# A change to a kernel

A Trainium2 kernel in raw Bass. Each change is traced through the code before it is run; then its result is given, and at the end why.

## The inputs

The reference program's inputs, by name, type and shape:

~~~text
x: float32 [6250, 256]
src: int32 [100000]
dst: int32 [100000]
edge_attr_20: float32 [100000, 20]
L0_gnn_Wf1: float32 [20, 256]
L0_gnn_bf1: float32 [256]
L0_gnn_Wf2: float32 [256, 256]
L0_gnn_bf2: float32 [256]
L0_gnn_Wu1: float32 [256, 256]
L0_gnn_bu1: float32 [256]
L0_gnn_Wu2: float32 [256, 256]
L0_gnn_bu2: float32 [256]
L0_gnn_gamma: float32 [256]
L0_gnn_beta: float32 [256]
L0_mix_Wqkv: float32 [256, 768]
L0_mix_Wproj: float32 [256, 256]
L0_mix_bproj: float32 [256]
L0_mix_ln_g: float32 [256]
L0_mix_ln_b: float32 [256]
L0_mix_Wg1: float32 [256, 64]
L0_mix_bg1: float32 [64]
L0_mix_Wg2: float32 [64, 256]
L0_mix_bg2: float32 [256]
L0_ffn_W_fx: float32 [256, 512]
L0_ffn_b_fx: float32 [512]
L0_ffn_W_x: float32 [256, 512]
L0_ffn_b_x: float32 [512]
L0_ffn_W_slice: float32 [64, 64]
L0_ffn_b_slice: float32 [64]
L0_ffn_W_q: float32 [64, 64]
L0_ffn_W_k: float32 [64, 64]
L0_ffn_W_v: float32 [64, 64]
L0_ffn_W_out: float32 [512, 256]
L0_ffn_b_out: float32 [256]
L0_ffn_temperature: float32 [1, 8, 1, 1]
~~~

## The kernel

This version passes the check below. Parts that the changes do not touch are left out, as marked.

~~~python
from contextlib import ExitStack
import concourse.bass as bass
from concourse import mybir
from concourse.alu_op_type import AluOpType as ALU
F32 = mybir.dt.float32
F32R = mybir.dt.float32r
I32 = mybir.dt.int32
ACT = mybir.ActivationFunctionType
X = mybir.AxisListType.X
ds = bass.ds
P = 128
NODES, C = 6250, 256
CB = C // P
NT = -(-NODES // P)
TAIL = NODES - (NT - 1) * P
NPAD = NT * P
GT = 7
NG = NT // GT
GC = GT * P
HC = GC // 2
# ... lines 21 to 24 left out
EPAD = NCH * EC
TRASH = NODES
PAD_SRC = NODES + P
# ... lines 28 to 30 left out
WINDOWED = 2
# ... lines 32 to 34 left out
FH, FD, FG = 8, 64, 64
HG = FH * FG
HGB = HG // P
EPS = 1e-5
BIAS_ROWS = 33
# ... lines 40 to 54 left out
def combine_moments(nc, dve, m, t0, n, step, base):
# ... lines 56 to 59 left out
    nc.vector.tensor_tensor(d, half(1), half(4), ALU.subtract).then_inc(step, 1)
# ... lines 61 to 69 left out
def clear_table(eng, g, k):
    flat = g.sums_dram[k].rearrange("(p r) c -> p (r c)", p=P)
    width = g.zeros.shape[1]
    for n in range(CLEARS):
        eng.dma_start(flat[:, n * width:(n + 1) * width], g.zeros).then_inc(g.table_clear[k], 16)
def first_layernorm(nc, sem, sb, g):
# ... lines 76 to 91 left out
    weights_in = sem("a_weights_in")
# ... lines 93 to 97 left out
    with nc.Block() as block:
        @block.sync
        def _(sp):
            for k, (t0, n) in enumerate(parts[:-1]):
                sp.dma_start(x[:, t0:t0 + n, :], split_rows(g.x_dram, t0, n)).then_inc(x_in[k], 16)
            sp.wait_ge(tail_clear, 1)
            sp.dma_start(x[0:TAIL, NT - 1, :], g.x_dram[(NT - 1) * P:NODES, :]).then_inc(x_in[last], 16)
            for k, (t0, n) in enumerate(parts):
                sp.wait_ge(xn_ready, t0 + n)
                sp.dma_start(split_rows(g.xn_dram, t0, n), xn[:, t0:t0 + n, :]).then_inc(xn_out, 16)
            sp.wait_ge(xn_out, 16 * len(parts))
        @block.gpsimd
        def _(pool):
            nc.gpsimd.memset(g.zeros, 0.0).then_inc(zero_ready, 1)
            nc.gpsimd.memset(g.ident[:], 0.0).then_inc(filled, 1)
            nc.gpsimd.memset(g.earlier[:], 1.0).then_inc(filled, 1)
            pool.wait_ge(filled, 2)
            nc.gpsimd.affine_select(out=g.ident[:], in_=g.ident[:], compare_op=ALU.not_equal, fill=1.0,
                                    base=0, pattern=[[-1, P]], channel_multiplier=1)
            nc.gpsimd.affine_select(out=g.earlier[:], in_=g.earlier[:], compare_op=ALU.is_gt, fill=0.0,
                                    base=0, pattern=[[-1, P]], channel_multiplier=1)
            nc.gpsimd.iota(g.trash_i[:], pattern=[[0, 1]], base=TRASH, channel_multiplier=1)
        @block.scalar
        def _(act):
            with nc.allow_non_contiguous_dma(reason="bias columns: a few hundred elements"):
                for t, src in g.weights:
                    act.dma_start(t[:], src).then_inc(weights_in, 16)
            act.wait_ge(bias_clear, len(g.biases))
            for whole, _, row in g.biases:
                for k in (0, BIAS_ROWS - 1):
                    act.dma_start(whole[k:k + 1, :], row).then_inc(bias_in, 16)
            act.wait_ge(zero_ready, 1)
            clear_table(act, g, 0)
            for k in range(len(parts)):
                t0, n = parts[k]
                act.wait_ge(var_ready, k + 1)
                nc.scalar.activation(m.rstd[:, t0:t0 + n], m.rstd[:, t0:t0 + n], ACT.Sqrt).then_inc(std_ready, 1)
            act.wait_ge(weights_in, 16 * len(g.weights))
        @block.vector
        def _(dve):
            nc.vector.memset(x[:, NT - 1, :], 0.0).then_inc(tail_clear, 1)
            for whole, _, _ in g.biases:
                nc.vector.memset(whole[:], 0.0).then_inc(bias_clear, 1)
            nc.vector.memset(ones_f[:], 1.0).then_inc(ones_filled, 1)
            dve.wait_ge(ones_filled, 1)
            nc.vector.tensor_copy(g.ones2[:], ones_f[:])
            def gather_stats(k):
                t0, n = parts[k]
                dve.wait_ge(x_in[k], 16)
                for t in range(t0, t0 + n):
                    nc.vector.bn_stats(m.raw[:, t, :], x[:, t, :]).then_inc(stats, 1)
                dve.wait_ge(stats, t0 + n)
                combine_moments(nc, dve, m, t0, n, step, MOMENT_STEPS * k)
                dve.wait_ge(step, MOMENT_STEPS * (k + 1))
                dve.sem_inc(var_ready, 1)
            def normalise(k):
                t0, n = parts[k]
                dve.wait_ge(std_ready, k + 1)
                nc.vector.reciprocal(m.rstd[:, t0:t0 + n], m.rstd[:, t0:t0 + n]).then_inc(rstd_ready, 1)
                dve.wait_ge(rstd_ready, k + 1)
                for t in range(t0, t0 + n):
                    nc.vector.tensor_scalar(xn[:, t, :], x[:, t, :], m.mean[:, t:t + 1],
                                            m.rstd[:, t:t + 1], ALU.subtract, ALU.mult).then_inc(xn_ready, 1)
            for k in range(len(parts)):
                gather_stats(k)
                if k:
                    normalise(k - 1)
            normalise(last)
            dve.wait_ge(bias_in, 32 * len(g.biases))
            for k, (whole, halves, _) in enumerate(g.biases):
                low = slice(BIAS_ROWS - 1, BIAS_ROWS)
                nc.vector.tensor_copy(halves[:], whole[:]).then_inc(halved, 1)
                dve.wait_ge(halved, k + 1)
                nc.vector.tensor_tensor(halves[low, :], whole[low, :], halves[low, :].bitcast(F32), ALU.subtract)
# ... lines 172 to 197 left out
    g.wu1 = sb("wu1", [P, CB, C], F32)
    g.wu2 = sb("wu2", [P, CB, C], F32)
    g.bu1 = sb("bu1", [P, CB], F32)
# ... lines 201 to 229 left out
def messages_and_attention(nc, sem, sb, g):
    HE = EC // 2
# ... lines 232 to 247 left out
    spread = sb("spread", [P, WINDOWED, P], F32)
# ... lines 249 to 252 left out
    hidT = sb("hidT", [P, 2, CB, HE], F32)
# ... lines 254 to 266 left out
    hps = [g.ps[0], g.ps[1]]
# ... lines 268 to 278 left out
    hid_made = sem("e_hid_made")
    hid_ready = sem("e_hid_ready")
# ... lines 281 to 352 left out
    with nc.Block() as block:
        @block.sync
        def _(sp):
# ... lines 356 to 389 left out
            def gram(s, slot):
                if slot == 0:
                    if is_first(s):
                        sp.wait_ge(t_made, T_SCORES + 4 * NG)
# ... lines 394 to 408 left out
            def output(s, slot):
# ... lines 410 to 416 left out
                if slot == 12 and not (isinstance(s, int) and s == NG - 1):
# ... lines 418 to 426 left out
            store_res(NG - 1)
            sp.wait_ge(res_out, 16 * NG)
        @block.gpsimd
        def _(pool):
# ... lines 431 to 492 left out
        @block.tensor
        def _(pe):
            T = nc.tensor
            def hidden(i, p, h):
                c = 2 * i + p
                pe.wait_ge(attr_ready, 2 * c + h + 1)
                for f in range(CB):
                    if not (is_first(c) and h == 0):
                        pe.wait_ge(hid_ready, 2 * (2 * c + h) - 1 + f)
                    mm = T.matmul(hps[f][:], wf1_parts[:, ds(f * P, P)], attr_parts[:, h, :], start=True, stop=True)
                mm.then_inc(hid_made, 1)
            def filt(i, p, j):
                c = 2 * i + p
                h = j // 2
                if j % 2 == 0:
                    pe.wait_ge(hid_ready, 4 * c + 2 * h + 2)
                if not (is_first(c) and j < 2):
                    pe.wait_ge(msg_ready, PAIRS * c + j - 1)
                for t in range(2):
                    out = fps[j % 2][:, ds(t * C, C)]
                    T.matmul(out, g.ones2[:], g.bf2[:], start=True, stop=False)
                    for f in range(CB):
                        mm = T.matmul(out, hidT[:, h, f, ds((2 * (j % 2) + t) * P, P)], g.wf2[:, f, :],
                                      start=False, stop=f == CB - 1)
                mm.then_inc(filt_made, 1)
            def merge(i, p, j):
# ... lines 519 to 528 left out
                for t in range(2):
                    for k, half in enumerate((msg_high, msg_low)):
# ... lines 531 to 533 left out
            def spread_rows(c):
# ... lines 535 to 538 left out
                for k in range(WINDOWED):
                    mm = T.matmul(sps[:, ds(k * C, C)], spread[:, k, :], window[:, k, :], start=True, stop=True)
# ... lines 541 to 566 left out
            def k_product(s, j):
                h, f = j // CB, j % CB
                for b in range(CB):
                    mm = T.matmul(bankK[:, 0:HC], g.wqkv[:, b, ds(C + f * P, P)],
                                  g.xT[:, b, ds(s * GC + h * HC, HC)], start=b == 0, stop=b == CB - 1)
                mm.then_inc(k_made, 1)
            def scores(s, slot):
                if slot < 4:
# ... lines 575 to 577 left out
                    tiles = pair_tiles(slot)
                    turn_rows(bankT, xn[:, tiles[0]:tiles[-1] + 1, :], len(tiles)).then_inc(t_made, 1)
# ... lines 580 to 584 left out
                if isinstance(s, int) and s == NG - 1 and slot == 10:
# ... lines 586 to 590 left out
            def gram(s, slot):
# ... lines 592 to 603 left out
                if GRAM_SLOT < slot <= GRAM_SLOT + GT:
                    t = slot - GRAM_SLOT - 1
                    if t == 0:
                        pe.wait_ge(stage_in, 16 * (NG + s + 1))
                    pe.wait_ge(node_ready, GT * s + t + 1)
                    rows = rows_of(s * GT + t)
                    for b in range(CB):
                        mm = T.matmul(bankG[:, ds(b * C, C)], xn[0:rows, t, ds(b * P, P)], e_node[0:rows, t % 2, :],
                                      start=is_first(s) and t == 0 and b == 0,
                                      stop=isinstance(s, int) and s == NG - 1 and t == GT - 1 and b == CB - 1,
# ... lines 614 to 631 left out
            def output(s, slot):
# ... lines 633 to 642 left out
                if 5 <= slot < 7:
# ... lines 644 to 646 left out
                    for b in range(CB):
                        mm = T.matmul(bankK[0:GH, 0:HC], g.wg1f[:, b, :], turnedT[:, b, ds(h * HC, HC)],
                                      start=b == 0, stop=b == CB - 1)
                    mm.then_inc(k_made, 1)
                if 7 <= slot < 11:
# ... lines 652 to 654 left out
                    T.matmul(bankK[:, 0:HC], g.wg2[:, ds(f * P, P)], hid[:, ds(h * HC, HC)],
                             start=True, stop=True).then_inc(k_made, 1)
                if 8 <= slot < 12:
# ... lines 658 to 660 left out
                    for b in range(CB):
                        mm = T.matmul(bankT[:, 0:HC], g.wqm[:, b, ds(f * P, P)],
                                      g.xT[:, b, ds(s * GC + h * HC, HC)], start=b == 0, stop=b == CB - 1)
                    mm.then_inc(t_made, 1)
                if slot >= 12:
# ... lines 666 to 668 left out
                    for n, t in enumerate(pair_tiles(k)):
# ... lines 670 to 687 left out
        @block.scalar
        def _(act):
            A = nc.scalar
            def silu(i, p, h):
                c = 2 * i + p
                act.wait_ge(hid_made, 2 * c + h + 1)
                if not is_first(c):
                    act.wait_ge(filt_made, PAIRS * (c - 1) + 2 * h + 2)
                for f in range(CB):
                    A.activation(hidT[:, h, f, :], hps[f][:], ACT.Silu, bias=g.bf1[:, f:f + 1]).then_inc(hid_ready, 1)
            def copy_sums(i, p, j):
                c = 2 * i + p
                act.wait_ge(sum_made, PAIRS * c + j + 1)
                if not is_first(i):
                    for k in range(TABLES):
                        act.wait_ge(added[k], 16 * PER * (c - 1))
                A.activation(summed[p][:, ds(2 * j, 2), :], sps[:].rearrange("p (t c) -> p t c", c=C),
                             ACT.Copy).then_inc(sum_ready, 1)
            def high_attr(i, p, h):
                c = 2 * i + p
                act.wait_ge(attr_in[h], 48 * (c + 1))
                if not is_first(c):
                    act.wait_ge(hid_made, 2 * (c - 1) + h + 1)
                A.activation(attr_parts[:, h, :], attr[:, h, :], ACT.Copy).then_inc(attr_rounded, 1)
            def high_half(i, p, j):
                c = 2 * i + p
                act.wait_ge(msg_ready, PAIRS * c + j + 1)
                A.activation(msg_high[:, j % 2, :, :], msg[:, j % 2, :, :], ACT.Copy).then_inc(high_ready, 1)
            def copy_rows(c, p):
# ... lines 717 to 719 left out
                A.activation(gathered[p][:, ds(ET - WINDOWED, WINDOWED), :],
                             sps[:].rearrange("p (t c) -> p t c", c=C), ACT.Copy).then_inc(spread_out, 1)
            def chunk(i, p, last, work):
                if not is_first(2 * i + p):
                    copy_sums(i + p - 1, 1 - p, 3)
# ... lines 725 to 728 left out
                copy_sums(i, p, 0)
# ... lines 730 to 733 left out
                copy_sums(i, p, 1)
# ... lines 735 to 740 left out
                copy_sums(i, p, 2)
# ... lines 742 to 745 left out
            def copy_turned(dst, c0, n):
                A.activation(dst[:, :, ds(c0, n * P)].rearrange("p f (t n) -> p f t n", n=P),
                             bankT[:, 0:n * C].rearrange("p (t f n) -> p f t n", f=CB, n=P),
                             ACT.Copy).then_inc(t_free, 1)
            def scores(s, slot):
                if slot < 4:
                    act.wait_ge(t_made, T_SCORES + 4 * s + slot + 1)
                    copy_turned(g.xT, s * GC + slot * 2 * P, len(pair_tiles(slot)))
                if isinstance(s, int) and s == NG - 1 and slot == 14:
                    act.wait_ge(var_ready, 1)
                    A.activation(m.rstd[:], m.rstd[:], ACT.Sqrt).then_inc(std_ready, 1)
            def gram(s, slot):
                if slot in EXP_SLOTS:
                    j = EXP_SLOTS.index(slot)
                    h, f = j // CB, j % CB
                    n = tail_cols(s, h) if isinstance(s, int) and s == NG - 1 else HC
# ... lines 762 to 765 left out
                    A.activation(turnedT[:, f, ds(h * HC, n)], bankK[:, 0:n], ACT.Exp, bias=g.neg_k_max[:, f:f + 1],
                                 accum_out=g.k_sum[:, f, ds(2 * s + h, 1)]).then_inc(k_free, 1)
            def output(s, slot):
# ... lines 769 to 774 left out
                if 5 <= slot < 7:
                    h = slot - 5
                    act.wait_ge(k_made, k0 + h + 1)
                    A.activation(hid[:, ds(h * HC, HC)], bankK[0:GH, 0:HC], ACT.Gelu,
                                 bias=g.bg1f[:, 0:1]).then_inc(k_free, 1)
                if 7 <= slot < 11:
# ... lines 781 to 783 left out
                    A.activation(gate[:, f, ds(h * HC, HC)], bankK[:, 0:HC], ACT.Sigmoid,
                                 bias=g.bg2[:, f:f + 1]).then_inc(k_free, 1)
# ... lines 786 to 800 left out
            copy_sums(NCH // 2 - 1, 1, 3)
        @block.vector
        def _(dve):
            V = nc.vector
            def low_attr(i, p, h):
                c = 2 * i + p
                dve.wait_ge(attr_rounded, 2 * c + h + 1)
                V.tensor_tensor(attr_parts[64:SPAN, h, :], attr[64:SPAN, h, :],
                                attr_parts[64:SPAN, h, :].bitcast(F32), ALU.subtract).then_inc(attr_ready, 1)
# ... lines 810 to 814 left out
            def indicate(c):
# ... lines 816 to 818 left out
                for k in range(WINDOWED):
                    op = V.tensor_scalar(spread[:, k, :], dst_row[:, ds(k * P, P)],
                                         window_row[:, ds(WINDOWED * c + k, 1)], None, ALU.is_equal)
                op.then_inc(spread_ready, 1)
            def low_half(i, p, j):
                c = 2 * i + p
                dve.wait_ge(high_ready, PAIRS * c + j + 1)
                V.tensor_tensor(msg_low[:, j % 2, :, :], msg[:, j % 2, :, :], msg_high[:, j % 2, :, :].bitcast(F32),
                                ALU.subtract).then_inc(low_ready, 1)
# ... lines 828 to 883 left out
            def scores(s, slot):
# ... lines 885 to 889 left out
                if 5 <= slot < 9:
                    j = slot - 5
                    h, f = j // CB, j % CB
                    n = tail_cols(s, h) if isinstance(s, int) and s == NG - 1 else HC
                    dve.wait_ge(k_made, K_SCORES + 4 * s + j + 1)
                    V.tensor_reduce(g.k_max[:, f, ds(2 * s + h, 1)], bankK[:, 0:n], X, ALU.max).then_inc(k_free, 1)
                if not (isinstance(s, int) and s == NG - 1):
                    return
                if slot == 9:
                    dve.wait_ge(k_free, 1 + 4 * NG)
# ... lines 900 to 951 left out
            def output(s, slot):
# ... lines 953 to 957 left out
                if slot < 4:
                    if slot == 0:
                        dve.wait_ge(stage_in, 16 * (2 * NG + s + 1))
                    before = t0 + slot - 1 if slot >= 2 else t0 - T_OUT_PER + slot + 3
                    dve.wait_ge(t_made, before)
                    for n, t in enumerate(pair_tiles(slot)):
                        op = V.tensor_scalar(xhat[:, slot % 2, n, :], xn[:, t, :], m.mean[:, ds(s * GT + t, 1)],
                                             m.rstd[:, ds(s * GT + t, 1)], ALU.subtract, ALU.mult)
                    op.then_inc(xhat_ready, 1)
                if 4 <= slot < 8:
                    k = slot - 4
                    if k == 0:
                        dve.wait_ge(x_in, 16 * (s + 1) + (16 if isinstance(s, int) and s == NG - 1 else 0))
                    tiles = pair_tiles(k)
                    here = slice(tiles[0], tiles[-1] + 1)
                    V.tensor_tensor(res[:, here, :], res[:, here, :], xn[:, here, :], ALU.add).then_inc(presum_ready, 1)
                if 8 <= slot < 12:
# ... lines 975 to 978 left out
                    cols = gate[:, f, ds(h * HC, HC)]
                    V.tensor_tensor(cols, bankT[:, 0:HC], cols, ALU.mult).then_inc(t_free, 1)
                if slot >= 12:
                    k = slot - 12
                    tiles = pair_tiles(k)
                    here = slice(tiles[0], tiles[-1] + 1)
                    dve.wait_ge(presum_ready, 4 * s + k + 1)
                    dve.wait_ge(k_made, k0 + 6 + k + 1)
                    V.tensor_tensor(res[:, here, :], bankK[:, 0:len(tiles) * C].rearrange("p (t c) -> p t c", c=C),
# ... lines 988 to 1002 left out
            V.tensor_scalar(to_trash[:], src_f[:], trash_f[:, 0:1], -1.0, ALU.subtract, ALU.mult).then_inc(cols_ready, 1)
# ... lines 1004 to 1011 left out
            V.tensor_tensor(extremes[:, 1, :], extremes[:, 1, :], extremes[:, 0, :], ALU.subtract).then_inc(win_step, 1)
# ... lines 1013 to 1015 left out
            V.tensor_tensor(wf1_parts[32:64, :], wf1_raw[32:64, :], wf1_parts[32:64, :].bitcast(F32),
                            ALU.subtract).then_inc(wf1_ready, 1)
# ... lines 1018 to 1021 left out
            V.tensor_reduce(widest[:], ends_all[0:1, 1, :], X, ALU.max).then_inc(win_step, 1)
            V.tensor_scalar(window_row[:], ends_all[:, 0, :], trash_f[:, 0:1], float(-TRASH), ALU.add,
                            ALU.add).then_inc(win_step, 1)
            dve.wait_ge(win_step, 8)
            V.tensor_scalar(wide_i[:], widest[:], float(P), None, ALU.is_ge).then_inc(win_step, 1)
            for t in range(ET):
                equal(0, 0, t)
            indicate(0)
            out_rows(0, 0)
            along(dve, chunk, scores, gram, output)
def update_nodes(nc, sem, sb, g):
    w = g.w
    wx_t = sb("wx_t", [FD, FH, C], F32)
    w_slice = sb("w_slice", [FD, FG], F32)
    b_x = sb("b_x", [FD, FH], F32)
    b_slice = sb("b_slice", [1, FG], F32)
# ... lines 1038 to 1046 stand in the diff
    row_stats = sem("u_row_stats")
    step = sem("u_step")
    root = sem("u_root")
    slice_in = sem("u_slice_in")
    m = g.mom
    parts_in = [sem(f"u_parts_in{p}") for p in range(2)]
    weights = update_weights(sb, g)
    weights_in = sem("u_weights_in")
    res_in = sem("u_res_in")
    agg_ready = sem("u_agg_ready")
    turned = sem("u_turned")
    turn_copied = sem("u_turn_copied")
    hid_made = sem("u_hid_made")
    hid_ready = sem("u_hid_ready")
    h_made = sem("u_h_made")
    h_ready = sem("u_h_ready")
    stats = sem("u_stats")
    chain = sem("u_chain")
    norm_ready = sem("u_norm_ready")
# ... lines 1066 to 1079 stand in the diff
    bps = [g.ps[6], g.ps[7]]
    FOLD_BIAS = 7
    heads = lambda ap: ap.rearrange("p (h n) -> p h n", h=FH)
    wide = lambda ap, n: ap.unsqueeze(2).to_broadcast([n, FH, FG])
    with nc.Block() as block:
        @block.sync
        def _(sp):
# ... lines 1087 to 1124 stand in the diff
                    nc.tensor.matmul(g.ps[b][:, ds(h * FG, FG)], wx_t[:, h, ds(b * P, P)], w_slice[:],
                                     start=True, stop=True)
            for h in range(FH):
                mm = nc.tensor.matmul(g.ps[2][0:1, ds(h * FG, FG)], b_x[:, h:h + 1], w_slice[:], start=True, stop=True)
            mm.then_inc(folded, 1)
            pe.wait_ge(fold, FOLD_BIAS)
            nc.tensor.matmul(g.ps[3][0:BIAS_ROWS, :], ends[:], bias[:], start=True, stop=True).then_inc(folded, 1)
            for s in range(NG):
                pe.wait_ge(norm_ready, CB * (s + 1))
                for k in range(4):
                    if 4 * s + k >= 2:
                        pe.wait_ge(back_ready, 4 * s + k - 1)
                    for t in range(2 * k, min(2 * k + 2, GT)):
                        for f in range(CB):
                            mm = nc.tensor.transpose(bps[k % 2][:, ds((t % 2 * CB + f) * P, P)],
                                                     hT[:, f, ds(s * GC + t * P, P)], g.ident[:])
                    mm.then_inc(back_made, 1)
        @block.scalar
        def _(act):
            with nc.allow_non_contiguous_dma(reason="bias columns: a few hundred elements"):
                for t, src in weights:
                    act.dma_start(t[:], src).then_inc(weights_in, 16)
                act.dma_start(wx_t[:], w["ffn_W_xT"]).then_inc(slice_in, 16)
                act.dma_start(w_slice[:], w["ffn_W_slice"]).then_inc(slice_in, 16)
                act.dma_start(b_x[:], w["ffn_b_x"].rearrange("(h d) -> d h", h=FH)).then_inc(slice_in, 16)
# ... lines 1150 to 1172 stand in the diff
            for s in range(NG):
                for f in range(CB):
                    cols = hT[:, f, ds(s * GC, GC)]
                    nc.scalar.activation(cols, cols, ACT.Identity, bias=shift[:, f:f + 1],
# ... lines 1177 to 1184 stand in the diff
                nc.vector.tensor_tensor(heads(bias[:]), heads(g.ps[2][0:1, :]),
                                        b_slice[:].unsqueeze(1).to_broadcast([1, FH, FG]), ALU.add).then_inc(fold, 1)
                dve.wait_ge(fold, 6)
                nc.vector.tensor_tensor(heads(bias[:]), heads(bias[:]), wide(inv_temp[0:1, :], 1),
                                        ALU.mult).then_inc(fold, 1)
                for b in range(CB):
# ... lines 1191 to 1203 stand in the diff
                                        ALU.subtract)
            def gather_sums(s):
                dve.wait_ge(parts_in[s % 2], 32 * (s // 2 + 1))
                a, b = part[s % 2]
# ... lines 1208 to 1213 stand in the diff
                nc.vector.memset(ends[:, k:k + 1], 1.0).then_inc(fold, 1)
            dve.wait_ge(slice_in, 80)
            nc.vector.tensor_scalar(temp[:], temp[:], 0.1, 5.0, ALU.max, ALU.min).then_inc(fold, 1)
            dve.wait_ge(fold, 4)
            nc.vector.reciprocal(inv_temp[:], temp[:]).then_inc(fold, 1)
# ... lines 1219 to 1224 stand in the diff
                    nc.vector.tensor_scalar(hT[:, f, ds(s * GC + h * HC, HC)], hps[f][:, 0:HC],
                                            g.bu2[:, f:f + 1], None, ALU.add).then_inc(h_ready, 1)
                    dve.wait_ge(h_ready, 4 * s + j + 1)
                    n = HC if s < NG - 1 else tail_cols(s, h)
                    nc.vector.bn_stats(raw[:, f, 2 * s + h, :],
                                       hT[:, f, ds(s * GC + h * HC, n)]).then_inc(stats, 1)
            dve.wait_ge(stats, 4 * NG)
            for f in range(CB):
                nc.vector.bn_aggr(mv[:, f, :], raw[:, f, :, :]).then_inc(chain, 1)
            dve.wait_ge(chain, 2)
            nc.vector.tensor_scalar(sd[:], mv[:, :, 1], EPS, None, ALU.add).then_inc(chain, 1)
            fold_slices()
            dve.wait_ge(chain, 4)
            nc.vector.reciprocal(sd[:], sd[:]).then_inc(chain, 1)
            dve.wait_ge(chain, 5)
# ... lines 1240 to 1243 left out
            nc.vector.tensor_tensor(shift[:], g.beta[:], shift[:], ALU.subtract).then_inc(chain, 1)
            dve.wait_ge(res_in, 16)
            for s in range(NG):
# ... lines 1247 to 1259 left out
def slice_tokens(nc, sem, sb, g):
# ... lines 1261 to 1284 left out
    ex = [sb(f"ex_{p}", [P, HG], F32) for p in range(RING)]
    wh = [sb(f"wh_{p}", [P, HG], F32R) for p in range(2)]
    wl = [sb(f"wl_{p}", [P, HG], F32R) for p in range(2)]
# ... lines 1288 to 1310 left out
    with nc.Block() as block:
        @block.tensor
        def _(pe):
# ... lines 1314 to 1320 left out
            def logits(t, r):
                bank = lps[r % 2][:]
# ... lines 1323 to 1325 left out
                nc.tensor.matmul(bank, g.ones2[:], g.logit_bias[:], start=True, stop=False)
                for b in range(CB):
                    for x, y in ((xTh, g.logit_high), (xTh, g.logit_low), (xTl, g.logit_high)):
                        mm = nc.tensor.matmul(bank, x[r % 2][:, b, :], y[:, b, :], start=False,
                                              stop=b == CB - 1 and x is xTl)
# ... lines 1331 to 1338 left out
            def tokens(t, r):
# ... lines 1340 to 1342 left out
                for x, y in ((wh, x2h), (wh, x2l), (wl, x2h)):
                    if x is wl:
                        pe.wait_ge(w_low, 2 * t + 2)
                    for q in range(HGB):
                        mm = nc.tensor.matmul(acc[q][:, 0:XW], x[r % 2][0:rows, ds(q * P, P)], y[r % 2][0:rows, :],
                                              start=is_known(t, 1) and x is wh and y is x2h,
                                              stop=isinstance(t, int) and t == NT - 1 and x is wl)
# ... lines 1350 to 1363 left out
        @block.scalar
        def _(act):
            A = nc.scalar
            def copy_xT(t, r):
                act.wait_ge(turned, t + 1)
                A.activation(xTh[r % 2][:], blocks(tps[:, 0:C]), ACT.Copy).then_inc(xT_high, 1)
            def expo(t, r):
                act.wait_ge(shifted, t + 1)
                A.activation(ex[r][:], ex[r][:], ACT.Exp).then_inc(exp_ready, 1)
            def copy_w(t):
                act.wait_ge(w_turned, t + 1)
                A.activation(g.wT[:, :, ds(t * P, P)], wps[:].rearrange("p (q n) -> p q n", q=HGB),
                             ACT.Copy).then_inc(wT_ready, 1)
            def round_both(t, r):
                act.wait_ge(x2_ready, t + 1)
                if isinstance(t, int) and t == NT - 1:
                    act.wait_ge(tok_made, t - 1)
                A.activation(x2h[r % 2][:], x2[r][:], ACT.Copy).then_inc(x_high, 1)
                act.wait_ge(w_ready, t + 1)
                for k in range(2):
                    cols = ds(k * HG // 2, HG // 2)
                    A.activation(wh[r % 2][:, cols], ex[r][:, cols], ACT.Copy).then_inc(w_high, 1)
            def step(t, r):
                if not is_known(t, LAG):
                    copy_w(t - LAG)
                if exists(t + 1):
                    copy_xT(t + 1, (r + 1) % RING)
                expo(t, r)
                if not is_known(t, 1):
                    round_both(t - 1, (r - 1) % RING)
            copy_xT(0, 0)
            over_tiles(act, step)
            round_both(NT - 1, (NT - 1) % RING)
            for t in range(NT - LAG, NT):
                copy_w(t)
        @block.gpsimd
        def _(pool):
            G = nc.gpsimd
            def low_halves(t, r):
                pool.wait_ge(x_high, t + 1)
                G.tensor_tensor(x2l[r % 2][:], x2[r][:], x2h[r % 2][:].bitcast(F32), ALU.subtract).then_inc(x_low, 1)
                for k in range(2):
                    cols = ds(k * HG // 2, HG // 2)
                    pool.wait_ge(w_high, 2 * t + k + 1)
                    G.tensor_tensor(wl[r % 2][:, cols], ex[r][:, cols], wh[r % 2][:, cols].bitcast(F32),
                                    ALU.subtract).then_inc(w_low, 1)
            def step(t, r):
                if not is_known(t, 1):
                    low_halves(t - 1, (r - 1) % RING)
            over_tiles(pool, step)
            low_halves(NT - 1, (NT - 1) % RING)
        @block.vector
        def _(dve):
            V = nc.vector
            def normalise(t, r):
                if not is_known(t, RING):
                    dve.wait_ge(x_low, t - RING + 1)
                V.tensor_scalar(x2[r][:, 0:C], g.res[:, t, :], m.mean[:, ds(t, 1)], m.rstd[:, ds(t, 1)],
                                ALU.subtract, ALU.mult).then_inc(x2_ready, 1)
            def low_xT(t, r):
                dve.wait_ge(xT_high, t + 1)
                V.tensor_tensor(xTl[r % 2][:], blocks(tps[:, 0:C]), xTh[r % 2][:].bitcast(F32),
                                ALU.subtract).then_inc(xT_low, 1)
# ... lines 1427 to 1456 left out
def slice_attention(nc, sem, sb, g):
# ... lines 1458 to 1466 left out
    tokT = sb("tokT", [P, CB, HG], F32)
    share = sb("share", [1, HG], F32)
    fxT = sb("fxT", [FD, HG], F32)
    qT = sb("qT", [FD, HG], F32)
    kT = sb("kT", [FD, HG], F32)
    v = sb("v", [FG, FH * FD], F32)
    at = sb("at", [FG, HG], F32)
    atT = sb("atT", [FG, HG], F32)
# ... lines 1475 to 1484 left out
    with nc.Block() as block:
        @block.sync
        def _(sp):
            for t, src in ((w_fx, w["ffn_W_fx"].rearrange("(b p) n -> p b n", p=P)),
                           (b_fx, w["ffn_b_fx"].rearrange("(a n) -> a n", a=1)),
                           (w_q, w["ffn_W_q"]), (w_k, w["ffn_W_k"]), (w_v, w["ffn_W_v"]),
                           (w_out, w["ffn_W_out"].rearrange("(h d) n -> d h n", h=FH))):
                sp.dma_start(t[:], src).then_inc(loaded, 16)
        @block.vector
        def _(dve):
# ... lines 1495 to 1529 left out
        @block.scalar
        def _(act):
            act.wait_ge(vec, 18)
            nc.scalar.activation(at[:], at[:], ACT.Exp, scale=float(FD) ** -0.5).then_inc(expo, 1)
        @block.tensor
        def _(pe):
# ... lines 1536 to 1575 left out
def slice_output(nc, sem, sb, g):
    ready = sem("j_ready")
# ... lines 1578 to 1587 left out
    with nc.Block() as block:
        @block.tensor
        def _(pe):
            pe.wait_ge(m_ready, 2)
            for u in range(NT):
                if u % 2 == 0 and u >= 16:
                    pe.wait_ge(ready, u // 2 - 7)
                out = yps[u // 2 % 8][:, ds(u % 2 * C, C)]
                nc.tensor.matmul(out, g.ones2[:], g.b_out[:], start=True, stop=False)
                pe.wait_ge(high_ready, u + 1)
                for x, y in ((w_high, m_high), (w_high, m_low), (w_low, m_high)):
                    if x is w_low:
                        pe.wait_ge(low_ready, u + 1)
                    for q in range(HGB):
                        mm = nc.tensor.matmul(out, x[u % 2][:, q, :], y[:, q, :], start=False,
                                              stop=x is w_low and q == HGB - 1)
                mm.then_inc(multiplied, 1)
        @block.scalar
        def _(act):
            for u in range(NT):
                if u >= 2:
                    act.wait_ge(multiplied, u - 1)
                nc.scalar.activation(w_high[u % 2][:], g.wT[:, :, ds(u * P, P)], ACT.Copy).then_inc(high_ready, 1)
        @block.vector
        def _(dve):
            nc.vector.tensor_copy(m_high[:], g.m_out[:]).then_inc(m_ready, 1)
            dve.wait_ge(m_ready, 1)
            nc.vector.tensor_tensor(m_low[:], g.m_out[:], m_high[:].bitcast(F32), ALU.subtract).then_inc(m_ready, 1)
            def low(u):
                dve.wait_ge(high_ready, u + 1)
                if u >= 2:
                    dve.wait_ge(multiplied, u - 1)
                nc.vector.tensor_tensor(w_low[u % 2][:], g.wT[:, :, ds(u * P, P)], w_high[u % 2][:].bitcast(F32),
                                        ALU.subtract).then_inc(low_ready, 1)
            def add(k):
                n = min(2, NT - 2 * k)
                dve.wait_ge(multiplied, 2 * k + n)
                here = g.res[:, ds(2 * k, n), :]
                nc.vector.tensor_tensor(here, yps[k % 8][:, 0:n * C].rearrange("p (t c) -> p t c", c=C), here,
                                        ALU.add).then_inc(ready, 1)
            for u in range(NT):
                low(u)
                if u % 2 and u >= 3:
                    add(u // 2 - 1)
            add(NT // 2 - 1)
            add(NT // 2)
        @block.sync
        def _(sp):
            done = 0
            whole = NT - 1
            for t0 in range(0, whole, 8):
                sp.wait_ge(ready, t0 // 2 + 4)
                sp.dma_start(split_rows(g.out_dram, t0, 8), g.res[:, t0:t0 + 8, :]).then_inc(stored[0], 16)
                done += 16
            sp.wait_ge(ready, -(-NT // 2))
            sp.dma_start(g.out_dram[whole * P:NODES, :], g.res[0:TAIL, whole, :]).then_inc(stored[1], 16)
            sp.wait_ge(stored[0], done)
            sp.wait_ge(stored[1], 16)
def gps_layer(nc, w, x, attr_T, src_rows, src_cols, dst_cols, dst_late, out):
    with ExitStack() as ctx:
        def sem(name):
            return ctx.enter_context(nc.semaphore(name))
        def sb(name, shape, dt):
            return ctx.enter_context(nc.sbuf_tensor(name, shape, dt))
# ... lines 1652 to 1660 left out
        g.sums_dram = [nc.dram_tensor(f"sums{k}", [ROWS, C], F32).ap() for k in range(TABLES)]
        g.ps = [ctx.enter_context(nc.psum_tensor(f"bank{b}", [P, 512], F32)) for b in range(8)]
# ... lines 1663 to 1666 left out
        g.ones2 = sb("ones2", [BIAS_ROWS, P], F32R)
        g.biases = []
        g.bf2, g.bproj, g.b_out = (bias_row(sb, g, name) for name in ("gnn_bf2", "mix_bproj", "ffn_b_out"))
        with ExitStack() as mixing:
            sb_mix = lambda *a: mixing.enter_context(nc.sbuf_tensor(*a))
            g.weights = mixing_weights(sb_mix, g)
            g.gate = sb_mix("gate", [P, CB, GC], F32)
# ... lines 1674 to 1677 left out
            g.k_max = sb_mix("k_max", [P, CB, 2 * NG], F32)
            g.neg_k_max = sb_mix("neg_k_max", [P, CB], F32)
            g.k_sum = sb_mix("k_sum", [P, CB, 2 * NG], F32)
# ... lines 1681 to 1688 left out
        g.logit_high = sb("logit_high", [P, CB, HG], F32R)
        g.logit_low = sb("logit_low", [P, CB, HG], F32R)
        g.logit_bias = sb("logit_bias", [BIAS_ROWS, HG], F32R)
# ... lines 1692 to 1699 left out
def kernel(**inputs):
# ... lines 1701 to 1706 left out
    src = np.full((EPAD,), PAD_SRC, np.int32)
    src[:EDGES] = a["src"]
    dst = np.zeros((EPAD,), np.int32)
    dst[:EDGES] = a["dst"]
    arrays = {
        "x": a["x"], "attr_T": attr_T, "src_rows": src.reshape(NCH, EC),
        "src_cols": np.ascontiguousarray(src.reshape(-1, P).T),
# ... lines 1714 to 1716 left out
    weights = {k[3:]: v for k, v in a.items() if k.startswith("L0_")}
    weights["mix_WqT"] = np.ascontiguousarray(weights["mix_Wqkv"][:, :C].T)
    weights["ffn_W_xT"] = np.ascontiguousarray(weights.pop("ffn_W_x").reshape(C, FH, FD).transpose(2, 1, 0))
# ... lines 1720 to 1722 left out
    w = {k: declare("w_" + k, v) for k, v in weights.items()}
    arrays.update({"w_" + k: v for k, v in weights.items()})
# ... lines 1725 to 1728 left out
~~~

## The check

Each version is built for the chip and then run in the instruction-level simulator with its race detector on. The run must end, and the outputs must be finite and agree with the reference within bounds. A version can fail by a data race, a semaphore race, a deadlock, NaN or inf, wrong values, a read of memory that it has not written, or a refusal by the build. The simulator fills memory that was never written with NaN and refuses most reads of bytes that still belong to an earlier tile. The race detector takes semaphore waits and drains, with what follows from them, as order. Queue order serves between TensorE's matmuls and transposes, except in the row-tile case below; on another engine it does not order a compute instruction's write after an earlier compute instruction's read, whatever the distance. It also counts as data races, when nothing orders them, two engines on one PSUM bank and 32-partition quadrant, reads included; two matmuls from different row tiles of one tiling mode into one bank and quadrant; and two Pool instructions in which different Q7 cores both read or both write the same 16 partitions, the cores being counted from each operand's start partition. A wait on an engine's compute instruction covers its earlier compute instructions. Most reads of SBUF or PSUM bytes last written under another tensor's name are refused, padding included.

## Change 1, to the kernel above

~~~diff
--- before.py
+++ after.py
@@ -1038,9 +1038,7 @@
     temp = sb("temp", [P, FH], F32)
     inv_temp = sb("inv_temp", [P, FH], F32)
     bias = sb("slice_bias", [1, HG], F32)
-    spread = sb("slice_bias_rows", [BIAS_ROWS, HG], F32)
     ends = sb("slice_bias_ends", [1, BIAS_ROWS], F32)
-    w_logit = sb("w_logit", [P, CB, HG], F32)
     logit_w = sem("u_logit_w")
     fold = sem("u_fold")
     folded = sem("u_folded")
@@ -1066,14 +1064,23 @@
     back_made = sem("u_back_made")
     back_ready = sem("u_back_ready")
     part = [[sb(f"part{p}{k}", [P, GT, C], F32) for k in range(TABLES)] for p in range(2)]
-    aggT = sb("aggT", [P, CB, GC], F32)
-    hidT = sb("u_hidT", [P, CB, GC], F32)
+    agg_high, agg_low = sb("agg_high", [P, CB, GC], F32R), sb("agg_low", [P, CB, GC], F32R)
+    hid_high, hid_low = sb("hid_high", [P, CB, GC], F32R), sb("hid_low", [P, CB, GC], F32R)
+    hidT = [part[p][1][:].rearrange("p t c -> p (t c)").rearrange("p (b n) -> p b n", b=CB) for p in range(2)]
+    wu1h, wu1l = sb("wu1h", [P, CB, C], F32R), sb("wu1l", [P, CB, C], F32R)
+    wu2h, wu2l = sb("wu2h", [P, CB, C], F32R), sb("wu2l", [P, CB, C], F32R)
+    wu_high, wu_low = sem("u_wu_high"), sem("u_wu_low")
+    turn_low = sem("u_turn_low")
+    hid_rounded, hid_lowered = sem("u_hid_rounded"), sem("u_hid_lowered")
     hT = sb("hT", [P, CB, NPAD], F32)
     raw = sb("bn_raw", [P, CB, 2 * NG, 6], F32)
     mv = sb("bn_mv", [P, CB, 2], F32)
     sd = sb("bn_sd", [P, CB], F32)
     scale = sb("bn_scale", [P, CB], F32)
     shift = sb("bn_shift", [P, CB], F32)
+    flat = [part[p][0][:].rearrange("p t c -> p (t c)") for p in range(2)]
+    w_logit = flat[0][:, 0:CB * HG].rearrange("p (b n) -> p b n", b=CB)
+    spread = flat[1][0:BIAS_ROWS, 0:HG]
     turn = [g.ps[0], g.ps[1]]
     ups = [g.ps[2], g.ps[3]]
     hps = [g.ps[4], g.ps[5]]
@@ -1087,38 +1094,44 @@
             for s in range(NG):
                 if s >= 2:
                     sp.wait_ge(turned, 4 * (s - 1))
+                    sp.wait_ge(hid_lowered, 4 * (s - 1))
                 for k in range(TABLES):
                     sp.dma_start(part[s % 2][k][:], split_rows(g.sums_dram[k], s * GT, GT)).then_inc(parts_in[s % 2], 16)
             sp.dma_start(g.res[:], split_rows(g.res_dram, 0, NT)).then_inc(res_in, 16)
         @block.tensor
         def _(pe):
-            for s in range(NG):
+            def turn_sums(s):
                 pe.wait_ge(agg_ready, s + 1)
                 for k in range(4):
                     if 4 * s + k >= 2:
-                        pe.wait_ge(turn_copied, 4 * s + k - 1)
+                        pe.wait_ge(turn_low, 4 * s + k - 1)
                     for t in range(2 * k, min(2 * k + 2, GT)):
                         for b in range(CB):
                             mm = nc.tensor.transpose(turn[k % 2][:, ds((t % 2 * CB + b) * P, P)],
                                                      part[s % 2][0][:, t, ds(b * P, P)], g.ident[:])
                     mm.then_inc(turned, 1)
-                pe.wait_ge(turn_copied, 4 * s + 4)
-                if s == 0:
-                    pe.wait_ge(weights_in, 16 * len(weights))
-                for w, src, bank, made, ready in ((g.wu1, aggT, ups, hid_made, hid_ready),
-                                                  (g.wu2, hidT, hps, h_made, h_ready)):
-                    if w is g.wu2:
-                        pe.wait_ge(hid_ready, 4 * s + 4)
-                    for j in range(4):
-                        h, f = j // CB, j % CB
-                        if 4 * s + j >= 2:
-                            pe.wait_ge(ready, 4 * s + j - 1)
-                        for b in range(CB):
-                            mm = nc.tensor.matmul(bank[f][:, 0:HC], w[:, b, ds(f * P, P)], src[:, b, ds(h * HC, HC)],
-                                                  start=b == 0, stop=b == CB - 1)
-                        mm.then_inc(made, 1)
+            def product(s, wh, wl, high, low, bank, made, ready):
+                for j in range(4):
+                    h, f = j // CB, j % CB
+                    if 4 * s + j >= 2:
+                        pe.wait_ge(ready, 4 * s + j - 1)
+                    for b in range(CB):
+                        for k, (x, y) in enumerate(((wh, high), (wh, low), (wl, high))):
+                            mm = nc.tensor.matmul(bank[f][:, 0:HC], x[:, b, ds(f * P, P)],
+                                                  y[:, b, ds(h * HC, HC)], start=b == 0 and k == 0,
+                                                  stop=b == CB - 1 and k == 2)
+                    mm.then_inc(made, 1)
+            turn_sums(0)
+            pe.wait_ge(wu_low, 2)
+            for s in range(NG):
+                pe.wait_ge(turn_low, 4 * s + 4)
+                product(s, wu1h, wu1l, agg_high, agg_low, ups, hid_made, hid_ready)
+                if s + 1 < NG:
+                    turn_sums(s + 1)
+                pe.wait_ge(hid_lowered, 4 * s + 4)
+                product(s, wu2h, wu2l, hid_high, hid_low, hps, h_made, h_ready)
             pe.wait_ge(slice_in, 80)
-            pe.wait_ge(turn_copied, 4 * NG)
+            pe.wait_ge(turn_low, 4 * NG)
             pe.wait_ge(hid_ready, 4 * NG)
             for b in range(CB):
                 for h in range(FH):
@@ -1150,23 +1163,35 @@
                 act.dma_start(b_slice[:], as_row(w["ffn_b_slice"])).then_inc(slice_in, 16)
                 act.dma_start(temp[:], w["ffn_temperature"].rearrange("a h b c -> (a b c) h").to_broadcast([P, FH]))\
                   .then_inc(slice_in, 16)
-            for s in range(NG):
+            def copy_sums(s):
                 for k in range(4):
                     n = 2 if k < 3 else 1
                     act.wait_ge(turned, 4 * s + k + 1)
                     if s:
                         act.wait_ge(hid_made, 4 * s)
                     nc.scalar.activation(
-                        aggT[:, :, ds(k * 2 * P, n * P)].rearrange("p f (t n) -> p f t n", n=P),
+                        agg_high[:, :, ds(k * 2 * P, n * P)].rearrange("p f (t n) -> p f t n", n=P),
                         turn[k % 2][:, 0:n * C].rearrange("p (t f n) -> p f t n", f=CB, n=P),
                         ACT.Copy).then_inc(turn_copied, 1)
+            def round_hidden(s, j):
+                cols = ds(j // CB * HC, HC)
+                act.wait_ge(hid_ready, 4 * s + j + 1)
+                if s:
+                    act.wait_ge(h_made, 4 * s)
+                nc.scalar.activation(hid_high[:, j % CB, cols], hidT[s % 2][:, j % CB, cols],
+                                     ACT.Copy).then_inc(hid_rounded, 1)
+            copy_sums(0)
+            for s in range(NG):
                 for j in range(4):
                     h, f = j // CB, j % CB
                     act.wait_ge(hid_made, 4 * s + j + 1)
-                    if s:
-                        act.wait_ge(h_made, 4 * s)
-                    nc.scalar.activation(hidT[:, f, ds(h * HC, HC)], ups[f][:, 0:HC], ACT.Silu,
+                    nc.scalar.activation(hidT[s % 2][:, f, ds(h * HC, HC)], ups[f][:, 0:HC], ACT.Silu,
                                          bias=g.bu1[:, f:f + 1]).then_inc(hid_ready, 1)
+                    if j:
+                        round_hidden(s, j - 1)
+                round_hidden(s, 3)
+                if s + 1 < NG:
+                    copy_sums(s + 1)
             act.wait_ge(chain, 3)
             nc.scalar.activation(sd[:], sd[:], ACT.Sqrt).then_inc(chain, 1)
             act.wait_ge(chain, 8)
@@ -1177,8 +1202,27 @@
                                          scale=scale[:, f:f + 1]).then_inc(norm_ready, 1)
             act.wait_ge(step, MOMENT_STEPS)
             nc.scalar.activation(m.rstd[:], m.rstd[:], ACT.Sqrt).then_inc(root, 1)
+        @block.gpsimd
+        def _(pool):
+            for s in range(NG):
+                for j in range(4):
+                    cols = ds(j // CB * HC, HC)
+                    pool.wait_ge(hid_rounded, 4 * s + j + 1)
+                    nc.gpsimd.tensor_tensor(hid_low[:, j % CB, cols], hidT[s % 2][:, j % CB, cols],
+                                            hid_high[:, j % CB, cols].bitcast(F32),
+                                            ALU.subtract).then_inc(hid_lowered, 1)
         @block.vector
         def _(dve):
+            def low_sums(s):
+                for k in range(4):
+                    n = 2 if k < 3 else 1
+                    dve.wait_ge(turn_copied, 4 * s + k + 1)
+                    cols = ds(k * 2 * P, n * P)
+                    tiles = lambda ap: ap.rearrange("p f (t n) -> p f t n", n=P)
+                    nc.vector.tensor_tensor(
+                        tiles(agg_low[:, :, cols]),
+                        turn[k % 2][:, 0:n * C].rearrange("p (t f n) -> p f t n", f=CB, n=P),
+                        tiles(agg_high[:, :, cols].bitcast(F32)), ALU.subtract).then_inc(turn_low, 1)
             def fold_slices():
                 dve.wait_ge(fold, 5)
                 dve.wait_ge(folded, 1)
@@ -1191,13 +1235,13 @@
                     nc.vector.tensor_tensor(heads(w_logit[:, b, :]), heads(g.ps[b][:]), wide(inv_temp[:], P),
                                             ALU.mult).then_inc(logit_w, 1)
                 dve.wait_ge(logit_w, CB)
-                nc.vector.tensor_copy(g.logit_high[:], w_logit[:]).then_inc(logit_w, 1)
+                nc.vector.tensor_copy(g.logit_high[:], w_logit).then_inc(logit_w, 1)
                 dve.wait_ge(logit_w, CB + 1)
-                nc.vector.tensor_tensor(g.logit_low[:], w_logit[:], g.logit_high[:].bitcast(F32), ALU.subtract)
+                nc.vector.tensor_tensor(g.logit_low[:], w_logit, g.logit_high[:].bitcast(F32), ALU.subtract)
                 dve.wait_ge(folded, 2)
-                nc.vector.tensor_copy(spread[:], g.ps[3][0:BIAS_ROWS, :]).then_inc(fold, 1)
+                nc.vector.tensor_copy(spread, g.ps[3][0:BIAS_ROWS, :]).then_inc(fold, 1)
                 dve.wait_ge(fold, 8)
-                nc.vector.tensor_copy(g.logit_bias[:], spread[:]).then_inc(fold, 1)
+                nc.vector.tensor_copy(g.logit_bias[:], spread).then_inc(fold, 1)
                 dve.wait_ge(fold, 9)
                 low = slice(BIAS_ROWS - 1, BIAS_ROWS)
                 nc.vector.tensor_tensor(g.logit_bias[low, :], spread[low, :], g.logit_bias[low, :].bitcast(F32),
@@ -1208,6 +1252,11 @@
                 nc.vector.tensor_tensor(a[:], a[:], b[:], ALU.add).then_inc(agg_ready, 1)
             gather_sums(0)
             dve.wait_ge(weights_in, 16 * len(weights))
+            for k, (w_f, high, low) in enumerate(((g.wu1, wu1h, wu1l), (g.wu2, wu2h, wu2l))):
+                nc.vector.tensor_copy(high[:], w_f[:]).then_inc(wu_high, 1)
+                dve.wait_ge(wu_high, k + 1)
+                nc.vector.tensor_tensor(low[:], w_f[:], high[:].bitcast(F32), ALU.subtract).then_inc(wu_low, 1)
+            low_sums(0)
             nc.vector.memset(ends[:], 0.0).then_inc(fold, 1)
             dve.wait_ge(fold, 1)
             for k in (0, BIAS_ROWS - 1):
@@ -1219,6 +1268,7 @@
             for s in range(NG):
                 if s + 1 < NG:
                     gather_sums(s + 1)
+                    low_sums(s + 1)
                 for j in range(4):
                     h, f = j // CB, j % CB
                     dve.wait_ge(h_made, 4 * s + j + 1)
~~~

### Trace

1. Diff in order.
 - Drops `slice_bias_rows` and `w_logit`.
 - Drops `aggT` and `u_hidT`. Adds F32R `agg_high/low`, `hid_high/low` and `wu1h/l`, `wu2h/l`, plus five semaphores. `hidT[p]` becomes a view of `part[p][1]`, `w_logit` a view of `part[0][0]`, `spread` a view of `part[1][0]`.
 - SP: load s also waits `hid_lowered >= 4*(s-1)`.
 - PE: `turn_sums`, `product` with three terms, and `turn_sums(s+1)` between the two products.
 - ACT: `copy_sums` into `agg_high`, Silu into `hidT[s%2]`, `round_hidden`.
 - Pool: new block writing `hid_low`.
 - DVE: `low_sums`, weight splitting, `fold_slices` on the views.

2. Shapes. NT=49, NG=7, GC=896, HC=448. One `part` tile has 7*256=1792 columns = 2*896, so the `(b n)` split with b=2 gives n=GC. `w_logit` takes 1024 of 1792 columns and `spread` 33 rows by 512. `a, b = part[s % 2]` fixes TABLES at 2, so index 1 exists. All views fit.

3. Turn banks: does PE overwrite a bank still being read? Chunk i=4s+k uses bank k%2 and waits `turn_low >= i-1`, which is chunk i-2 done on DVE. DVE's chunk waited `turn_copied >= i+1`, so ACT has left the bank before DVE enters. For s=1, k=0: wait 3 covers chunk 2 on bank 0. For s=6, k=3: wait 26 covers chunk 25 on bank 1. ACT and DVE are never in one bank together, since DVE reads only after ACT's increment and ACT's next read of it needs a new `turned`.

4. `agg_high` and `agg_low` reuse. `copy_sums(s)` waits `hid_made >= 4*s`, so product 1 of s-1 has finished reading both. `low_sums(s)` waits for `turn_copied`, which follows that ACT wait, so `agg_low` inherits the order. PE reads after `turn_low >= 4*s+4`. Closed.

5. `hidT` over `part[s%2][1]`: can Silu overwrite summands that DVE still reads? The add increments `agg_ready` to s+1, PE waits for it in `turn_sums(s)`, and `hid_made` follows. Silu waits `hid_made >= 4*s+j+1`. The next DMA into that tile is load s+2, which waits `hid_lowered >= 4*(s+1)`, all four Pool reads of s. Pool's waits on `hid_rounded` cover ACT's reads. For load 2: `hid_lowered` 4; for load 6: 20, the end of group 4, same parity. The DMA's name and Silu's name are the same tensor, so no foreign-name read arises. Loads 0 and 1 have no earlier user in this phase.

6. `hid_high` and `hid_low`. `round_hidden(s, j)` waits `hid_ready >= 4*s+j+1`, its own engine's Silu, and `h_made >= 4*s`, product 2 of s-1. Pool waits `hid_rounded`, thereby inheriting the reuse wait. PE waits `hid_lowered >= 4*s+4`, which also implies all roundings. The four (j%2, j//2) pairs cover both f and both halves, so nothing is read unwritten.

7. Is there a cycle? Group 0: PE does `turn_sums(0)`, needing `low_sums(0)` for its third chunk. DVE reaches that after `weights_in` and the weight split, neither of which needs PE. ACT copies meanwhile. PE then waits `wu_low` 2 and `turn_low` 4, does product 1, and `turn_sums(1)` needs `agg_ready` 2: DVE runs `gather_sums(1)` first in its loop. Chunk 6 needs `turn_low` 5, so `turn_copied` 5, so ACT past Silu 0..3 and `round_hidden(0, 3)`; these need only `hid_made` 4, already issued. Product 2 then needs `hid_lowered` 4, and at j=2 `h_ready` 1, which DVE gives after `low_sums(1)`. No loop.

8. Middle group, s=3. ACT's `round_hidden(3, 0)` waits `h_made` 12, product 2 of s=2, which PE issues before product 1 of 3. That product's `h_ready` needs come from DVE iteration 2, after `low_sums(3)`, already fed. DVE's `gather_sums(4)` needs load 4, needing `hid_lowered` 12 and `turned` 12: Pool's group 2, independent of DVE's h phase of iteration 3. Last group: neither `turn_sums` nor `copy_sums` nor `low_sums` is called for 7, so the three agree at 28 counts.

9. Product banks. `ups[f]` at item 4s+j for j>=2 or s>=1 waits `hid_ready >= 4s+j-1`, the Silu two items before in the same bank. `hps` does the same with `h_ready`. The six matmuls start at b=0,k=0 and stop at b=1,k=2, one group per bank, so the accumulate flags are right: the Trainium skill's PSUM page has the first matmul clear the bits and the rest add.

10. Removed wait: PE no longer waits `weights_in`. DVE waits it before splitting and PE waits `wu_low` 2. Second copy and subtraction are separated by `wu_high` 2. ACT's read of `g.bu1` follows `hid_made`, hence `wu_low`, hence `weights_in`. Closed.

11. Fold phase. PE waits `turn_low` 28, so banks 0 and 1 are free of ACT and DVE; `hid_ready` 28 frees bank 2 and bank 3. DVE writes `w_logit` after `stats` 28 and so after `h_made` 28, which follows every transpose reading `part[0][0]` (last s=6) and `part[1][0]` (last s=5). The `logit_w` and `fold` counts are unchanged: ends 1, 2, 3, temp 4, inverse 5. `spread` is written by DVE before `fold` 8 lets it be read; row 32 is inside 0:33.

12. Legality. Pool's operands are all SBUF and cover partitions 0 to 127, so each core keeps its own slice. `low_sums` has one PSUM input. Its PSUM pattern has free dims f step 128, t step 256, n step 1: three dims, and the Trainium skill's DVE operands page gives `tensor_tensor` three 3-D patterns, the partition being counted apart. Matmul operands are F32R written by F32R-output instructions, on both sides, with 448 columns under the 512 limit.

13. Space. Removed 2048+4096+7168+7168=20480 bytes; added 4*7168+4*2048=36864; net +16384. Known live tiles: `g.res` 50176, `hT` 50176, `part` 28672, halves 28672, weight halves 8192, `wx_t` 8192, logit pair 8192, logit bias 2048: 184320. `wu1`, `wu2`, constants, bias rows and small tiles add roughly 15000, near 199500 against about 212800. Other allocations lie in left-out lines, so the total cannot be formed; nothing printed exceeds the limit.

14. Weighing. Every new buffer has its reuse wait and no wait cycle appears. The riskiest new access is Silu into `part[s%2][1]`, closed ahead by `agg_ready` through `hid_made` and behind by `sp.wait_ge(hid_lowered, 4 * (s - 1))`. The three-term split keeps nearly full precision. The remaining risk is SBUF space in unseen lines. The forecast is a pass.

Verdict before the run: it passes the check (chance of passing: 80 in 100).

### Result

The version passed the check.

## Why change 1 passed

A near version deadlocked:

~~~text
DeadlockException: Deadlock detected!
simulate(): machine quiescent with 53 timeline(s) still parked — deadlock:
  core 0 I-21649: parked on SemWait { wait: SyncWait { sync_type: semaphore, id: 195, ant_name: Some("u_turned"), wait_mode: sem_ge_imm, wait_value: Some(8), wait_reg: None }, receive_overhead_ns: 0 }
  core 0 I-21726: parked on SemWait { wait: SyncWait { sync_type: semaphore, id: 200, ant_name: Some("u_h_ready"), wait_mode: sem_ge_imm, wait_value: Some(1), wait_reg: None }, receive_overhead_ns: 29 }
[cut]
~~~

From that version to this one (the hunks that bear on the fault; 2 others are left out):

~~~diff
--- before.py
+++ after.py
@@ -1101,5 +1101,5 @@
         @block.tensor
         def _(pe):
-            for s in range(NG):
+            def turn_sums(s):
                 pe.wait_ge(agg_ready, s + 1)
                 for k in range(4):
@@ -1111,24 +1111,26 @@
                                                      part[s % 2][0][:, t, ds(b * P, P)], g.ident[:])
                     mm.then_inc(turned, 1)
+            def product(s, wh, wl, high, low, bank, made, ready):
+                for j in range(4):
+                    h, f = j // CB, j % CB
+                    if 4 * s + j >= 2:
+                        pe.wait_ge(ready, 4 * s + j - 1)
+                    for b in range(CB):
+                        for k, (x, y) in enumerate(((wh, high), (wh, low), (wl, high))):
+                            mm = nc.tensor.matmul(bank[f][:, 0:HC], x[:, b, ds(f * P, P)],
+                                                  y[:, b, ds(h * HC, HC)], start=b == 0 and k == 0,
+                                                  stop=b == CB - 1 and k == 2)
+                    mm.then_inc(made, 1)
+            turn_sums(0)
+            pe.wait_ge(wu_low, 2)
+            for s in range(NG):
                 pe.wait_ge(turn_low, 4 * s + 4)
-                if s == 0:
-                    pe.wait_ge(wu_low, 2)
-                for wh, wl, high, low, bank, made, ready in (
-                        (wu1h, wu1l, agg_high, agg_low, ups, hid_made, hid_ready),
-                        (wu2h, wu2l, hid_high, hid_low, hps, h_made, h_ready)):
-                    if wh is wu2h:
-                        pe.wait_ge(hid_lowered, 4 * s + 4)
-                    for j in range(4):
-                        h, f = j // CB, j % CB
-                        if 4 * s + j >= 2:
-                            pe.wait_ge(ready, 4 * s + j - 1)
-                        for b in range(CB):
-                            for k, (x, y) in enumerate(((wh, high), (wh, low), (wl, high))):
-                                mm = nc.tensor.matmul(bank[f][:, 0:HC], x[:, b, ds(f * P, P)],
-                                                      y[:, b, ds(h * HC, HC)], start=b == 0 and k == 0,
-                                                      stop=b == CB - 1 and k == 2)
-                        mm.then_inc(made, 1)
+                product(s, wu1h, wu1l, agg_high, agg_low, ups, hid_made, hid_ready)
+                if s + 1 < NG:
+                    turn_sums(s + 1)
+                pe.wait_ge(hid_lowered, 4 * s + 4)
+                product(s, wu2h, wu2l, hid_high, hid_low, hps, h_made, h_ready)
             pe.wait_ge(slice_in, 80)
-            pe.wait_ge(turn_copied, 4 * NG)
+            pe.wait_ge(turn_low, 4 * NG)
             pe.wait_ge(hid_ready, 4 * NG)
             for b in range(CB):
~~~

The place most likely to break is the ring between PE and DVE. In its loop at s=0, DVE runs `gather_sums(1)` and `low_sums(1)` before the first `h_ready` increment. `low_sums(1)` waits `turn_copied` 5, which needs ACT's copy of chunk 4, hence `turned` 5 from PE.

In the near version the transposes of group 1 stood after both products of group 0. Product 2 of group 0 waits `ready, 4 * s + j - 1` at j=2, that is `h_ready` 1. DVE gives that only after `low_sums(1)`, so the ring closes. The message shows the wait on `u_h_ready` with value 1. The other printed wait, `u_turned` with value 8, fits SP's load for s=3: `turned` stays at 4, enough for load 2 but not for load 3. The owning engines are inferred from the code, as the message does not name them.

This version issues `turn_sums(s + 1)` between the two products. Its chunk 6 needs `turn_low` 5. ACT reaches that copy after `round_hidden(0, 3)`, and its `hid_made` wait of 4 is met by product 1. DVE then finishes `low_sums(1)` and supplies `h_ready`.

The rule comes from the code and the message: each queue's waits must be met by work queued before the point that depends on them. That the near version would hang on a chip is not run.

The trace in hindsight. The forecast was right, and step 7 decided it: it traced chunk 6, `turn_low` 5 and `h_ready` 1, the ring on which the near version stopped.

Step 8 is false in "That product's `h_ready` needs come from DVE iteration 2": product 2 of s=2 waits for 7, 8, 9 and 10, and DVE iteration 1 already gives 7 and 8. The order still holds.

Step 13 rested on a guess for the small tiles and on left-out allocations; the pass settles that the build finds space. It also settles the doubts about the views over `part` and the reuse of the turn banks in the checker.

To carry over. When a product loop is split and another engine's next-group work is placed ahead of its drain of the current group, check that the producer queues its next-group step before its first wait on that drain, with the first group's numbers.
